# A change to a kernel

A Trainium2 kernel in raw Bass. Each change is traced through the code before it is run; then its result is given, and at the end why.

## The inputs

From the reference program:

~~~python
kernel_name = 'mk_decoder_preln_d1_seqx_r4_6d44ad'
~~~

The reference program's inputs, by name, type and shape:

~~~text
x: float32 [8, 512, 512]
ctx_1024: float32 [8, 64, 256]
mask_BxS2_bf1: bool [8, 64]
L0_attn_Wq: float32 [16, 512, 32]
L0_attn_bq: float32 [16, 32]
L0_attn_Wk: float32 [16, 512, 32]
L0_attn_bk: float32 [16, 32]
L0_attn_Wv: float32 [16, 512, 32]
L0_attn_bv: float32 [16, 32]
L0_attn_Wo: float32 [512, 512]
L0_attn_bo: float32 [512]
L0_xattn_Wq: float32 [512, 2048]
L0_xattn_Wk: float32 [256, 1024]
L0_xattn_Wv: float32 [256, 1024]
L0_xattn_Wo: float32 [2048, 512]
L0_ffn_A: float32 [8, 64, 512]
L0_ffn_Bw: float32 [8, 512, 64]
L0_ffn_Wg: float32 [8, 512]
~~~

## The kernel

This version passes the check below. Parts that the changes do not touch are left out, as marked.

~~~python
import concourse.bass as bass
from concourse import mybir
from concourse.alu_op_type import AluOpType as ALU
from contextlib import ExitStack
F32 = mybir.dt.float32
F32R = mybir.dt.float32r
F16 = mybir.dt.float16
BF16 = mybir.dt.bfloat16
U8 = mybir.dt.uint8
ACT = mybir.ActivationFunctionType
AX = mybir.AxisListType.X
P = 128
B, T, D = 8, 512, 512
TT = T // P
KT = D // P
H, HD = 16, D // 16
QUADS = H * HD // P
HQ = H // QUADS
XH, XG, XD = 16, 8, 128
S = 64
DC = 256
CT = DC // P
E, R = 8, 64
# ... lines 24 to 28 left out
def product(nc, out, lhs, rhs, start, stop):
    pairs = [(lhs[0], rhs[0]), (lhs[0], rhs[1]), (lhs[1], rhs[0])]
    for n, (a, b) in enumerate(pairs):
        last = nc.tensor.matmul(out, a, b, start=start and n == 0, stop=stop and n == 2)
    return last
def wait_all(engine, *waits):
# ... lines 35 to 41 stand in the diff
    COLS = KV + 2 * HH * D
    USES, BANKS = 2 + HH * KT + BP * HH, 6
    assert USES % BANKS == 0
    BS = B * S
    with ExitStack() as ctx:
        def sb(name, shape, dt):
            return ctx.enter_context(nc.sbuf_tensor("c_" + name, shape, dt))
        def sem(name):
            return ctx.enter_context(nc.semaphore("c_" + name))
        c_raw = sb("c_raw", [P, CT, BS], F32)
        c_hi, c_lo = (sb(f"c_{n}", [P, CT, BS], F32R) for n in ("hi", "lo"))
        w_raw = sb("w_raw", [P, 2, COLS], F32)
        w_hi, w_lo = (sb(f"w_{n}", [P, 2, COLS], F32R) for n in ("hi", "lo"))
        kv_hi, kv_lo = (sb(f"kv_{n}", [P, 2, 2, BS], F32R) for n in ("hi", "lo"))
        ws_raw = sb("ws_raw", [P, 2, 4 * D], F32)
        ws_hi, ws_lo = self_split
        stats = sb("stats", [P, TT, 6], F32)
        moments = sb("moments", [P, TT, 2], F32)
        var_eps, rstd, minus_half = (sb(n, [P, TT], F32) for n in ("var_eps", "rstd", "minus_half"))
        m_out = sb("m_out", [P, B, KT, HH, S], F32)
        bank = [ctx.enter_context(nc.psum_tensor(f"c_bank{n}", [P, 512], F32)) for n in range(BANKS)]
# ... lines 63 to 73 left out
        x_loaded, stats_ready, moments_ready, var_ready = sem("x_loaded"), sem("stats_ready"), sem("moments_ready"), sem("var_ready")
# ... lines 75 to 83 left out
        def _(sp):
            sp.dma_start(c_raw[:, :, :], ctx_t).then_inc(ctx_loaded, 16)
            sp.dma_start(w_raw[:, 0, 0:KV], w_group[0, :, 0:KV]).then_inc(kv0_loaded, 16)
            sp.dma_start(w_raw[:, 0, KV:], w_group[0, :, KV:]).then_inc(w_loaded[0], 16)
            def load_self(k):
                sp.dma_start(ws_raw[:, k % 2, :], w_self[:, k, :]).then_inc(ws_loaded[k % 2], 16)
# ... lines 90 to 96 stand in the diff
                wait_all(sp, (m_by_act, n * 4 + 4), (m_by_dve, n * 4 + 4))
                sp.dma_start(m_dram[:, :, bass.ds(n, 1), :].rearrange("b p g m -> p b (g m)"),
                             m_out[:, :, :, :, :].rearrange("p b t h s -> p b (t h s)")).then_inc(m_stored, 16)
                wait_all(sp, (vw_by_act, n * 4 + 4), (vw_by_dve, n * 4 + 4))
                rows = vw_dram[:, :, bass.ds(n, 1), :].rearrange("(bp b2) (h s) g e -> b2 h s bp (g e)", b2=2, h=HH)
                for b2 in range(2):
                    for h in range(HH):
                        sp.dma_start(rows[b2, h], vw_out[b2 * S:(b2 + 1) * S, :, h, :]).then_inc(vw_stored, 16)
            sp.sem_inc(m_stored, 16)
            sp.sem_inc(vw_stored, 64)
# ... lines 107 to 179 left out
        def _(dve):
# ... lines 181 to 192 left out
            def group(n, par, self_tile=None):
# ... lines 194 to 206 left out
                dve.wait_ge(vw_stored, n * 64 + 64)
                for u in range(3 + HH * KT, USES, 2):
                    bp, h = divmod(u - 2 - HH * KT, HH)
                    dve.wait_ge(bank_full, n * USES + u + 1)
                    nc.vector.tensor_copy(vw_out[:, bp, h, :], bank[u % BANKS][:, :]).then_inc(vw_by_dve, 1)
            with dve.Fori(0, XG // 2 - 1) as i:
                for par in range(2):
# ... lines 214 to 220 stand in the diff
            dve.wait_ge(moments_ready, TT)
            nc.vector.tensor_scalar(var_eps[:, :], moments[:, :, 1], EPS, None, ALU.add).then_inc(var_ready, 1)
# ... lines 223 to 229 stand in the diff
        def _(pe):
            pe.wait_ge(ctx_lo_ready, 1)
            def group(n, par, first):
                if first:
# ... lines 234 to 236 left out
                def drained(u):
                    before, m = (u - BANKS, n) if u >= BANKS else (u - BANKS + USES, n - 1)
                    if u < BANKS and first:
                        return
                    if before < 2:
                        pe.wait_ge(kv_lo_ready, m * 2 + before + 1)
                    elif before < 2 + HH * KT:
                        pe.wait_ge((m_by_act, m_by_dve)[before % 2], m * 4 + (before - 2) // 2 + 1)
                    else:
                        pe.wait_ge((vw_by_act, vw_by_dve)[before % 2], m * 4 + (before - 2 - HH * KT) // 2 + 1)
# ... lines 247 to 271 left out
def units_of_batch():
    out = []
    for q in range(QUADS):
        for i in range(TT):
            step = max(1, TT // (i + 1)) if i < 2 else 1
            step = min(step, HQ)
            for j in range(0, HQ, step):
# ... lines 279 to 308 stand in the diff
        def pb(name):
            return ctx.enter_context(nc.psum_tensor("a_" + name, [P, 512], F32))
        def sem(name):
            return ctx.enter_context(nc.semaphore("a_" + name))
        w_hi, w_lo = self_split
        bias = sb("bias", [P, 3, QUADS], F32)
        bias_q = sb("bias_q", [P, QUADS], F32)
        bo_all = sb("bo_all", [P, D], F32)
        ident_bf = sb("ident_bf", [P, P], BF16)
        causal = sb("causal", [P, P], F32)
        causal_bf = sb("causal_bf", [P, P], BF16)
        minus_half = sb("minus_half", [P, TT], F32)
        x_res = sb("x_res", [P, TT, D], F32)
        stats = sb("stats", [P, TT, 6], F32)
        moments = sb("moments", [P, TT, 2], F32)
        beat = sb("beat", [P, TT], F32)
        var_eps = sb("var_eps", [P, TT], F32)
        rstd = sb("rstd", [P, TT], F32)
        xt_hi, xt_lo = (sb(f"xt_{n}", [P, KT, T], F32R) for n in ("hi", "lo"))
        yt_hi, yt_lo = (sb(f"yt_{n}", [P, QUADS, T], F32R) for n in ("hi", "lo"))
        qk = [sb(f"qk{n}", [P, 4, T], F32R) for n in range(2)]
        Q_LO, Q_HI, K_HI, K_LO = range(4)
        stack = [sb(f"stack{n}", [3 * HD, 2, HQ, T], F32R) for n in range(2)]
        v_rest = sb("v_rest", [P, 2, D], F32)
        v = sb("v", [P, TT, H, 3, HD], BF16)
# ... lines 334 to 340 stand in the diff
        gemm = [pb(f"gemm{n}") for n in range(2)]
        score = [pb(f"score{n}") for n in range(2)]
        turned = [pb(f"turned{n}") for n in range(2)]
        out_y = [pb(f"out_y{n}") for n in range(2)]
        small_loaded, consts_pool, consts_ready = sem("small_loaded"), sem("consts_pool"), sem("consts_ready")
        x_loaded, x_res_loaded, x_res_ready = sem("x_loaded"), sem("x_res_loaded"), sem("x_res_ready")
        var_ready, rstd_ready, xn_ready = sem("var_ready"), sem("rstd_ready"), sem("xn_ready")
        gemm_full, gemm_drained = sem("gemm_full"), sem("gemm_drained")
# ... lines 349 to 351 left out
        v1_ready, v2_ready, v_ready = sem("v1_ready"), sem("v2_ready"), sem("v_ready")
        score_full, max_ready, probs_ready = sem("score_full"), sem("max_ready"), sem("probs_ready")
        turned_full, pt_hi_ready, pt_ready = sem("turned_full"), sem("pt_hi_ready"), sem("pt_ready")
        y_full, y_summed, y_ready = sem("y_full"), sem("y_summed"), sem("y_ready")
        yt_hi_ready = sem("yt_hi_ready")
        x1_stored = sem("x1_stored")
# ... lines 358 to 452 stand in the diff
            nc.gpsimd.memset(minus_half[:, :], -0.5).then_inc(consts_pool, 1)
            pool.wait_ge(consts_pool, 2)
            nc.gpsimd.affine_select(out=causal[:, :], in_=causal[:, :], compare_op=ALU.is_ge, fill=MASKED,
                                    base=0, pattern=[[-1, P]], channel_multiplier=1).then_inc(consts_pool, 1)
            pool.wait_ge(small_loaded, 32)
            def reciprocal_deviation(b):
                pool.wait_ge(var_ready, b)
                nc.gpsimd.tensor_tensor(rstd[:, :], var_eps[:, :], minus_half[:, :], ALU.pow).then_inc(rstd_ready, 1)
# ... lines 461 to 469 stand in the diff
                                            y_sum[:, g % 2, :].rearrange("p (h d) -> p h d", h=HQ),
                                            y_rec[:, g % 2, :].unsqueeze(2).to_broadcast([P, HQ, HD]),
                                            ALU.mult).then_inc(y_ready, 1)
# ... lines 473 to 554 stand in the diff
                nc.vector.bn_aggr(moments[:, t, :], stats[:, t, :]).then_inc(moments_ready, 1)
            def ln_variance(b):
                dve.wait_ge(moments_ready, 2 * TT * b)
# ... lines 558 to 573 stand in the diff
                    q, part = divmod(n, 2)
                    dve.wait_ge(qk_hi_ready, (b * QUADS + q) * 2 + part + 1)
                    ins = nc.vector.scalar_tensor_tensor(qk[q % 2][:, (Q_LO, K_LO)[part], :], bank[:, :],
                                                         bias_q[:, q:q + 1] if part == 0 else bias[:, 1, q:q + 1],
# ... lines 578 to 670 stand in the diff
                elif kind == "v":
                    half, pair = divmod(n, 2)
                    t, k4 = divmod(k, KT)
                    col, tok = WV + half * D // 2, (pair * 2 + t) * P
# ... lines 675 to 748 stand in the diff
    PAIRS = HS // P
    MW = XG * KT * 2 * S
    assert MW == XG * D and MW == KT * 2 * D
    def neighbour(b, t, d):
        bb, tt = b + (t + d) // TT, (t + d) % TT
        if isinstance(b, int) and not 0 <= bb < B:
            return None
        return bb, tt, bb * TT + tt
    with ExitStack() as ctx:
        def sb(name, shape, dt):
            return ctx.enter_context(nc.sbuf_tensor("b_" + name, shape, dt))
        def pb(name, shape=(P, 512)):
            return ctx.enter_context(nc.psum_tensor("b_" + name, list(shape), F32))
        def sem(name):
            return ctx.enter_context(nc.semaphore("b_" + name))
        vw_raw = sb("vw_raw", [P, MW], F32)
        m_hi, m_lo = ([sb(f"m{p}_{n}", [P, MW], F32R) for p in range(2)] for n in ("hi", "lo"))
        vw_hi, vw_lo = (sb(f"vw_{n}", [P, MW], F32R) for n in ("hi", "lo"))
        we_hi, we_lo = (sb(f"we_{n}", [P, KT, 2 * D], F32R) for n in ("hi", "lo"))
        wg_raw = sb("wg_raw", [P, KT, E], F32)
        wg = sb("wg", [P, KT, 2, E], F32R)
        ident = sb("ident", [P, P], F32)
# ... lines 771 to 781 left out
        xt2_hi, xt2_lo = (sb(f"xt2_{n}", [P, KT, P], F32R) for n in ("hi", "lo"))
        xt3_hi, xt3_lo = (sb(f"xt3_{n}", [P, KT, P], F32R) for n in ("hi", "lo"))
        row_max = sb("row_max", [P, XH], F32)
# ... lines 785 to 787 left out
        probs = sb("probs", [P, XH, S], F32)
        pt_hi, pt_lo = (sb(f"pt_{n}", [P, PAIRS, P], F32R) for n in ("hi", "lo"))
# ... lines 790 to 800 left out
        ht_hi, ht_lo = (sb(f"ht_{n}", [P, KT, P], F32R) for n in ("hi", "lo"))
        turn = [pb(f"turn{n}") for n in range(3)]
        score = pb("score", (P, 2, 512))
# ... lines 804 to 817 left out
        stats_ready = {k: sem(f"stats{k}_ready") for k in (2, 3)}
# ... lines 819 to 821 left out
        xn_ready = {k: sem(f"xn{k}_ready") for k in (2, 3)}
# ... lines 823 to 825 left out
        pt_full, pt_hi_ready, pt_ready = sem("pt_full"), sem("pt_hi_ready"), sem("pt_ready")
        score_full, masked, max_ready, shifted, exp_ready = sem("score_full"), sem("masked"), sem("max_ready"), sem("shifted"), sem("exp_ready")
        sum_ready, inv_ready, scale_ready, probs_ready = sem("sum_ready"), sem("inv_ready"), sem("scale_ready"), sem("probs_ready")
# ... lines 829 to 1252 left out
def build(nc, x, mask, w_group, ctx_t, w_self, bias_self, bo, w_experts, w_gate, out):
    m_dram = nc.dram_tensor("m_dram", [B, P, XG, KT * 2 * S], F32, kind="Internal").ap()
    vw_dram = nc.dram_tensor("vw_dram", [B, P, XG, D], F32, kind="Internal").ap()
    x1_dram = nc.dram_tensor("x1_dram", [B, T, D], F32, kind="Internal").ap()
    with ExitStack() as ctx:
        shared = ctx.enter_context(nc.sbuf_tensor("shared", [P, XG * D], F32))
# ... lines 1259 to 1269 stand in the diff
    import numpy as np
    import concourse.bacc as bacc
    from concourse.bass_utils import run_bass_kernel_spmd
    def rows(a):
        return a.reshape(-1, P, a.shape[-1]).transpose(1, 0, 2)
    heads = [np.asarray(w).transpose(1, 0, 2).reshape(D, H * HD) for w in (L0_attn_Wq, L0_attn_Wk, L0_attn_Wv)]
    w_self = rows(np.concatenate(heads + [np.asarray(L0_attn_Wo)], axis=1))
    bias_self = np.stack([np.asarray(v).reshape(QUADS, P).T for v in (L0_attn_bq, L0_attn_bk, L0_attn_bv)], axis=1)
# ... lines 1278 to 1280 left out
    w_group = np.concatenate([wk, wv, wq, wo], axis=2)
    ctx_t = rows(np.asarray(ctx_1024).reshape(B * S, DC).T)
# ... lines 1283 to 1295 left out
~~~

## The check

Each version is built for the chip and then run in the instruction-level simulator with its race detector on. The run must end, and the outputs must be finite and agree with the reference within bounds. A version can fail by a data race, a semaphore race, a deadlock, NaN or inf, wrong values, a read of memory that it has not written, or a refusal by the build. The simulator fills memory that was never written with NaN and refuses most reads of bytes that still belong to an earlier tile.

## Change 1, to the kernel above

~~~diff
--- before.py
+++ after.py
@@ -35,7 +35,7 @@
     values = [v if isinstance(v, int) else engine.snap(v) for _, v in waits]
     for (sem, _), v in zip(waits, values):
         engine.wait_ge(sem, v)
-def cross_products(nc, w_group, ctx_t, m_dram, vw_dram, w_self, self_split, x, x_in, xn, ident, vw_out, vw_stored):
+def cross_products(nc, w_group, ctx_t, m_dram, vw_dram, w_self, self_split, x, xn, ident, vw_out, vw_stored):
     HH = XH // XG
     BP = B // 2
     KV = 2 * CT * XD
@@ -90,7 +90,7 @@
             load_self(0)
             sp.dma_start(w_raw[:, 1, :], w_group[1]).then_inc(w_loaded[1], 16)
             load_self(1)
-            sp.dma_start(x_in[:, :, :], x[0].rearrange("(t p) c -> p t c", p=P)).then_inc(x_loaded, 16)
+            sp.dma_start(xn[:, :, :], x[0].rearrange("(t p) c -> p t c", p=P)).then_inc(x_loaded, 16)
             sp.wait_ge(ws_lo_ready, 2)
             load_self(2)
             def store(n, par):
@@ -214,7 +214,7 @@
                     group(i * 2 + par, par)
             dve.wait_ge(x_loaded, 16)
             for t in range(TT):
-                nc.vector.bn_stats(stats[:, t, :], x_in[:, t, :]).then_inc(stats_ready, 1)
+                nc.vector.bn_stats(stats[:, t, :], xn[:, t, :]).then_inc(stats_ready, 1)
             dve.wait_ge(stats_ready, TT)
             for t in range(TT):
                 nc.vector.bn_aggr(moments[:, t, :], stats[:, t, :]).then_inc(moments_ready, 1)
@@ -223,7 +223,7 @@
             group(XG - 2, 0, 1)
             dve.wait_ge(rstd_ready, 1)
             for t in range(TT):
-                nc.vector.tensor_scalar(xn[:, t, :], x_in[:, t, :], moments[:, t, 0:1], rstd[:, t:t + 1], ALU.subtract, ALU.mult)
+                nc.vector.tensor_scalar(xn[:, t, :], xn[:, t, :], moments[:, t, 0:1], rstd[:, t:t + 1], ALU.subtract, ALU.mult)
             group(XG - 1, 1, 2)
             split_self(3)
         @block.tensor
@@ -279,30 +279,54 @@
                 out.append((q, i, list(range(j, j + step))))
     return out
 STEPS = {"xt": 1, "yt": 1, "qk": KT, "v": 2 * KT, "o": KT}
-def beside_units(uses):
-    units = len(units_of_batch()) // 2
-    passes = {"xt": 8, "yt": 8, "qk": 3, "v": 1.5, "o": 3}
-    steps = [(kind, n, k) for kind, n in uses for k in range(STEPS[kind])]
-    out, done, total = [[] for _ in range(units)], 0, sum(passes[kind] for kind, _, _ in steps)
-    unit, completed = 0, -1
-    for kind, n, k in steps:
-        unit = max(unit, int(done / total * (units - 1)))
-        if k == STEPS[kind] - 1:
-            unit = max(unit, completed + 1)
-            completed = unit
-        out[unit].append((kind, n, k))
-        done += passes[kind]
-    assert not out[-1]
+TURNED_FROM = [2, 3, 9, 4]
+LENGTH = {"xt": 2, "yt": 2, "qk": 3, "v": 1.5, "o": 3}
+def beside_pairs(uses, pairs, front, length):
+    out, filled = [[] for _ in range(pairs)], []
+    rest = length - sum(LENGTH[kind] * STEPS[kind] for _, kind, _ in uses[:front])
+    done, pair = 0, 0
+    for at, (b, kind, n) in enumerate(uses):
+        for k in range(STEPS[kind]):
+            if at < front:
+                pair = at
+            else:
+                pair = max(pair, front + int(done / rest * (pairs - front)), filled[at - 2] + 1 if at > 1 else 0)
+                pair = max(pair, TURNED_FROM[n]) if kind == "yt" else pair
+                done += LENGTH[kind]
+            out[pair].append(((b, kind, n), k))
+        filled.append(pair)
     return out
-def self_attention(nc, x, self_split, bias_self, bo, x1_dram, x_in, xn, ident, vw_stored, m_dram, m_raw):
+def self_attention(nc, x, self_split, bias_self, bo, x1_dram, xn, ident, vw_stored, m_dram, m_raw):
     UNITS = units_of_batch()
     NU = len(UNITS)
     PQ = NU // QUADS
-    HU = NU // 2
+    NP = NU // 2
     GROUPS = QUADS * TT
     V3 = 3 * HD
     WQ, WK, WV, WO = (n * D for n in range(4))
     ENDS = [q * TT + i if heads[-1] == HQ - 1 else None for q, i, heads in UNITS]
+    AHEAD = [(0, "xt", k) for k in range(KT)] + [(0, *u) for u in (("qk", 0), ("qk", 1), ("v", 0), ("v", 1), ("qk", 2))]
+    def early(b):
+        ends = [(b - 1, "yt", 3)] + [(b - 1, "o", t) for t in range(TT)]
+        return [(b, *u) for u in (("qk", 3), ("v", 2), ("v", 3), ("qk", 4), ("qk", 5))] + (ends if b else [])
+    def late(b):
+        more = b + 1 < B
+        uses = [(b, "qk", 6), (b, "qk", 7)] + [(b + 1, "xt", k) for k in range(KT)] * more
+        uses += [(b + 1, "qk", 0), (b + 1, "qk", 1)] * more + [(b, "yt", 0), (b, "yt", 1)]
+        return uses + [(b + 1, "v", 0), (b + 1, "v", 1), (b + 1, "qk", 2)] * more + [(b, "yt", 2)]
+    LAST = [(B - 1, "yt", 3)] + [(B - 1, "o", t) for t in range(TT)]
+    def length(uses):
+        return sum(LENGTH[kind] * STEPS[kind] for _, kind, _ in uses)
+    BESIDE = [steps for b in range(B) for steps in (*beside_pairs(early(b), NP // 2, 1, length(early(1))),
+                                                    *beside_pairs(late(b), NP // 2, 2, length(late(0))))]
+    USES = AHEAD + [use for b in range(B) for use in early(b) + late(b)] + LAST
+    NUMBER = {use: u for u, use in enumerate(USES)}
+    FILLED = [[use for use, k in steps if k == STEPS[use[1]] - 1] for steps in BESIDE]
+    def pairs_filling(use):
+        return [g for g, uses in enumerate(FILLED) if use in uses][0]
+    for b in range(B):
+        assert all(2 * (pairs_filling((b, "qk", n)) + 2) >= b * NU + (n // 2 - 1) * PQ for n in (5, 7))
+        assert all(pairs_filling((b, "v", n)) >= b * NP + 1 for n in (2, 3))
     with ExitStack() as ctx:
         def sb(name, shape, dt):
             return ctx.enter_context(nc.sbuf_tensor("a_" + name, shape, dt))
@@ -334,7 +358,7 @@
         neg_max = sb("neg_max", [P, GROUPS * HQ], F32)
         sums = sb("sums", [P, GROUPS * HQ], F32)
         probs = sb("probs", [P, 2, T], F32)
-        pt_hi, pt_lo = (sb(f"pt_{n}", [P, 2, T], F16) for n in ("hi", "lo"))
+        pt_hi, pt_lo = (sb(f"pt_{n}", [P, 4, T], F16) for n in ("hi", "lo"))
         y_sum = sb("y_sum", [P, 2, P], F32)
         y_rec = sb("y_rec", [P, 2, HQ], F32)
         y = sb("y", [P, TT, D], F32)
@@ -358,95 +382,61 @@
         stats_ready, moments_ready = sem("stats_ready"), sem("moments_ready")
         m_loaded = sem("m_loaded")
         block = ctx.enter_context(nc.Block())
-        LATE = ([("xt", k) for k in range(KT)] + [("yt", 0), ("yt", 1), ("qk", 0), ("qk", 1), ("v", 0), ("v", 1),
-                                                  ("yt", 2), ("qk", 2), ("qk", 3)])
-        EARLY = [("v", 2), ("v", 3), ("yt", 3), ("qk", 4), ("qk", 5)] + [("o", t) for t in range(TT)] + [("qk", 6), ("qk", 7)]
-        AHEAD = [("xt", k) for k in range(KT)] + [("qk", 0), ("qk", 1), ("v", 0), ("v", 1), ("qk", 2), ("qk", 3)]
-        late, early = beside_units(LATE), beside_units(EARLY)
-        def only(steps, wanted):
-            return [[step for step in unit if wanted(step[0])] for unit in steps]
-        BESIDE = {"first": only(early, lambda kind: kind not in ("yt", "o")), "late": late, "early": early,
-                  "last": only(late, lambda kind: kind == "yt")}
-        def completed(steps):
-            return [(kind, n) for unit in steps for kind, n, k in unit if k == STEPS[kind] - 1]
-        USES = {"first": AHEAD + completed(BESIDE["first"]), "loop": completed(late) + completed(early),
-                "last": completed(BESIDE["last"]) + [("yt", 3)] + [("o", t) for t in range(TT)]}
-        FIRST, G_ALL = len(USES["first"]), len(USES["loop"])
-        assert G_ALL % 2 == 0 and FIRST % 2 == 0
-        for steps in (late, early):
-            ends = [m for m, unit in enumerate(steps) for kind, n, k in unit if kind == "qk" and n % 2 and k == KT - 1]
-            assert all(m + 1 + 1 >= (j + 1) * PQ - 1 for j, m in enumerate(ends))
-        def use_of(it, kind, n):
-            table = "first" if it is None else "last" if isinstance(it, int) and it == B - 1 else "loop"
-            u = USES[table].index((kind, n))
-            return (u if it is None else it * G_ALL + FIRST + u), gemm[u % 2]
+        TAIL_BANK = {LAST[0]: turned[0], LAST[3]: score[0], LAST[4]: score[1]}
+        for t in range(2):
+            TAIL_BANK[LAST[1 + t]] = gemm[(NUMBER[B - 1, "yt", 2] + 1 + t) % 2]
+        def bank_of(use):
+            return TAIL_BANK[use] if use in TAIL_BANK else gemm[NUMBER[use] % 2]
         def drained(use):
-            return use + 3
+            return NUMBER[use] + 1
         def values(u, part):
             half, pair = divmod(u, 2)
             return v[:, pair * 2:pair * 2 + 2, half * H // 2:(half + 1) * H // 2, part, :]
         def rest(u):
             return v_rest[:, u % 2, :].rearrange("p (t h d) -> p t h d", t=2, d=HD)
-        def next_batch(it):
-            return 0 if it is None else it + 1
-        def unit_at(b, n):
-            d = -1 if n < 0 else n // NU
-            if isinstance(b, int) and not 0 <= b + d < B:
-                return None
-            return b + d, n - d * NU
-        def halves(engine, half):
-            half(0, 0, None, BESIDE["first"], True)
-            with engine.Fori(0, B - 2) as b:
-                half(b, HU, b, BESIDE["late"], True)
-                half(b + 1, 0, b, BESIDE["early"], True)
-            half(B - 2, HU, B - 2, BESIDE["late"], False)
-            half(B - 1, 0, B - 2, BESIDE["early"], False)
-            half(B - 1, HU, B - 1, BESIDE["last"], False)
+        def pair_units(g):
+            return (2 * g, 2 * g + 1) if 0 <= g < B * NP else ()
         STACK_DMAS = 16 * 3 * HQ
         @block.sync
         def _(sp):
             def load_x(b):
-                sp.dma_start(x_in[:, :, :], x[bass.ds(b, 1)].rearrange("b (t p) c -> p (b t) c", p=P)).then_inc(x_loaded, 16)
-            def stack_quad(b, q, it):
-                sp.wait_ge(gemm_drained, drained(use_of(it, "qk", 2 * q + 1)[0]))
+                sp.dma_start(xn[:, :, :], x[b].rearrange("(t p) c -> p t c", p=P)).then_inc(x_loaded, 16)
+            def stack_quad(b, q):
+                sp.wait_ge(gemm_drained, drained((b, "qk", 2 * q + 1)))
                 st = stack[q % 2]
                 for j in range(HQ):
                     rows = slice(j * HD, (j + 1) * HD)
                     for r, (of_q, of_k) in enumerate([(Q_HI, K_HI), (Q_HI, K_LO), (Q_LO, K_HI)]):
                         sp.dma_start(raw(st[r * HD:(r + 1) * HD, :, j, :]),
                                      raw(qk[q % 2][rows, of_q:of_k + 1:of_k - of_q, :])).then_inc(stacked[q % 2], 16)
-            def store_x1(it):
+            def store_x1(b):
                 for t in range(TT):
-                    sp.wait_ge(gemm_drained, drained(use_of(it, "o", t)[0]))
-                    sp.dma_start(x1_dram[bass.ds(it, 1), t * P:(t + 1) * P, :].rearrange("b p c -> p (b c)"),
-                                 x_res[:, t, :]).then_inc(x1_stored, 16)
-            def half(b, n0, it, beside, more):
-                if n0:
-                    if more:
-                        sp.wait_ge(xn_ready, (b + 1) * TT)
-                        load_x(b + 2)
-                    sp.wait_ge(x1_stored, b * TT * 16 + 16)
-                    sp.dma_start(x_res[:, :, :], x[bass.ds(b, 1)].rearrange("b (t p) c -> p (b t) c", p=P)).then_inc(x_res_loaded, 16)
-                    if not (isinstance(b, int) and b == B - 1):
-                        stack_quad(b + 1, 0, it)
-                        stack_quad(b + 1, 1, it)
-                else:
-                    stack_quad(b, 2, it)
-                    if it is not None:
-                        store_x1(it)
-                    stack_quad(b, 3, it)
+                    sp.wait_ge(gemm_drained, drained((b, "o", t)))
+                    sp.dma_start(x1_dram[b, t * P:(t + 1) * P, :], x_res[:, t, :]).then_inc(x1_stored, 16)
             sp.dma_start(bias[:, :, :], bias_self).then_inc(small_loaded, 16)
             sp.dma_start(bo_all[:, :], bo.to_broadcast([P, D])).then_inc(small_loaded, 16)
-            sp.sem_inc(x1_stored, 16)
+            sp.wait_ge(gemm_drained, drained((0, "xt", KT - 1)))
             load_x(1)
-            stack_quad(0, 0, None)
-            stack_quad(0, 1, None)
-            halves(sp, half)
+            stack_quad(0, 0)
+            for b in range(B):
+                stack_quad(b, 1)
+                stack_quad(b, 2)
+                if b:
+                    store_x1(b - 1)
+                stack_quad(b, 3)
+                if b:
+                    sp.wait_ge(x1_stored, b * TT * 16)
+                sp.dma_start(x_res[:, :, :], x[b].rearrange("(t p) c -> p t c", p=P)).then_inc(x_res_loaded, 16)
+                if b + 2 < B:
+                    sp.wait_ge(gemm_drained, drained((b + 1, "xt", KT - 1)))
+                    load_x(b + 2)
+                if b + 1 < B:
+                    stack_quad(b + 1, 0)
             sp.wait_ge(vw_stored, XG * 64 + 64)
             sp.dma_start(m_raw, m_dram[0].rearrange("p g m -> p (g m)")).then_inc(m_loaded, 16)
             store_x1(B - 1)
             sp.wait_ge(m_loaded, 16)
-            sp.wait_ge(x1_stored, B * TT * 16 + 16)
+            sp.wait_ge(x1_stored, B * TT * 16)
         @block.gpsimd
         def _(pool):
             nc.gpsimd.memset(causal[:, :], 0.0).then_inc(consts_pool, 1)
@@ -461,9 +451,10 @@
             def values_third(b, u):
                 pool.wait_ge(v2_ready, b * 4 + u + 1)
                 nc.gpsimd.tensor_tensor(values(u, 2), rest(u), values(u, 1), ALU.subtract).then_inc(v_ready, 1)
-            def half(b, n0, it, beside, more):
-                g0 = GROUPS // 2 if n0 else 0
-                for g in range(g0, g0 + GROUPS // 2):
+            values_third(0, 0)
+            values_third(0, 1)
+            for b in range(B):
+                for g in range(GROUPS):
                     q, i = divmod(g, TT)
                     pool.wait_ge(y_summed, b * GROUPS + g + 1)
                     nc.gpsimd.tensor_tensor(y[:, i, q * P:(q + 1) * P].rearrange("p (h d) -> p h d", h=HQ),
@@ -473,82 +464,78 @@
                     if g == 1:
                         values_third(b, 2)
                         values_third(b, 3)
-                    if g == 2 and more:
+                    if g == 2 and b + 1 < B:
                         reciprocal_deviation(b + 1)
                     if g == 2 * TT + 2:
                         pool.wait_ge(x_res_loaded, b * 16 + 16)
                         nc.gpsimd.tensor_tensor(x_res[:, :, :], x_res[:, :, :], bo_all[:, :].unsqueeze(1).to_broadcast([P, TT, D]),
                                                 ALU.add).then_inc(x_res_ready, 1)
-                    if g in (3 * TT + 1, 3 * TT + 2) and not (isinstance(b, int) and b == B - 1):
+                    if g in (3 * TT + 1, 3 * TT + 2) and b + 1 < B:
                         values_third(b + 1, g - 3 * TT - 1)
-            values_third(0, 0)
-            values_third(0, 1)
-            halves(pool, half)
         @block.scalar
         def _(act):
-            def high_part(it, kind, n):
-                use, bank = use_of(it, kind, n)
-                act.wait_ge(gemm_full, use + 1)
+            def high_part(use):
+                b, kind, n = use
+                bank = bank_of(use)
+                act.wait_ge(gemm_full, NUMBER[use] + 1)
                 if kind == "xt":
                     nc.scalar.activation(xt_hi[:, n, :], bank[:, :], ACT.Copy).then_inc(xt_hi_ready, 1)
                 elif kind == "yt":
                     nc.scalar.activation(yt_hi[:, n, :], bank[:, :], ACT.Identity, bias=bias[:, 2, n:n + 1]).then_inc(yt_hi_ready, 1)
                 elif kind == "qk":
                     q, part = divmod(n, 2)
-                    b = next_batch(it)
-                    if part == 0 and not (it is None and q < 2):
+                    if part == 0 and b * 2 + q // 2:
                         act.wait_ge(stacked[q % 2], (b * 2 + q // 2) * STACK_DMAS)
                     nc.scalar.activation(qk[q % 2][:, (Q_HI, K_HI)[part], :], bank[:, :], ACT.Identity,
                                          bias=bias_q[:, q:q + 1] if part == 0 else bias[:, 1, q:q + 1]).then_inc(qk_hi_ready, 1)
                 elif kind == "v":
                     nc.scalar.activation(values(n, 0), bank[:, :].rearrange("p (t h d) -> p t h d", t=2, d=HD),
                                          ACT.Copy).then_inc(v1_ready, 1)
-            def values_second(it, n):
-                act.wait_ge(gemm_drained, drained(use_of(it, "v", n)[0]))
-                nc.scalar.activation(values(n, 1), rest(n), ACT.Copy).then_inc(v2_ready, 1)
-            def exps(b, n):
-                q, i, heads = UNITS[n]
+            def values_second(use):
+                act.wait_ge(gemm_drained, drained(use))
+                nc.scalar.activation(values(use[2], 1), rest(use[2]), ACT.Copy).then_inc(v2_ready, 1)
+            def exps(s):
+                q, i, heads = UNITS[s % NU]
                 width = (i + 1) * P
-                act.wait_ge(max_ready, b * NU + n + 1)
+                act.wait_ge(max_ready, s + 1)
                 for k, j in enumerate(heads):
                     c = (q * TT + i) * HQ + j
-                    ins = nc.scalar.activation(probs[:, n % 2, k * width:(k + 1) * width],
-                                               score[n % 2][:, k * width:(k + 1) * width], ACT.Exp,
+                    ins = nc.scalar.activation(probs[:, s % 2, k * width:(k + 1) * width],
+                                               score[s % 2][:, k * width:(k + 1) * width], ACT.Exp,
                                                bias=neg_max[:, c:c + 1], accum_out=sums[:, c:c + 1])
                 ins.then_inc(probs_ready, 1)
-            def probs_hi(b, n):
-                q, i, heads = UNITS[n]
+            def probs_hi(s):
+                q, i, heads = UNITS[s % NU]
                 width = (i + 1) * P * len(heads)
-                act.wait_ge(turned_full, b * NU + n + 1)
-                nc.scalar.activation(pt_hi[:, n % 2, 0:width], turned[n % 2][:, 0:width], ACT.Copy).then_inc(pt_hi_ready, 1)
-            def half(b, n0, it, beside, more):
-                for m in range(HU):
-                    exps(b, n0 + m)
-                    if unit_at(b, n0 + m - 1):
-                        probs_hi(*unit_at(b, n0 + m - 1))
-                    for kind, n in completed(beside[max(0, m - 1):m]):
-                        high_part(it, kind, n)
-                    for kind, n in completed(beside[max(0, m - 2):max(0, m - 1)]):
-                        if kind == "v":
-                            values_second(it, n)
-            for kind, n in AHEAD:
-                if (kind, n) == ("qk", 0):
+                act.wait_ge(turned_full, s + 1)
+                nc.scalar.activation(pt_hi[:, s % 4, 0:width], turned[s % 2][:, 0:width], ACT.Copy).then_inc(pt_hi_ready, 1)
+            for use in AHEAD:
+                if use[1:] == ("qk", 0):
                     act.wait_ge(consts_ready, 3)
-                high_part(None, kind, n)
-                if kind == "v":
-                    values_second(None, n)
-            halves(act, half)
-            probs_hi(B - 1, NU - 1)
-            high_part(B - 1, "yt", 3)
+                high_part(use)
+                if use[1] == "v":
+                    values_second(use)
+            for s in pair_units(0):
+                exps(s)
+            for g in range(B * NP):
+                for s in pair_units(g):
+                    probs_hi(s)
+                for use in FILLED[g - 1] if g else []:
+                    if use[1] == "v":
+                        values_second(use)
+                for s in pair_units(g + 1):
+                    exps(s)
+                for use in FILLED[g]:
+                    high_part(use)
+            high_part(LAST[0])
         @block.vector
         def _(dve):
-            dve.sem_inc(gemm_drained, 2)
             nc.vector.tensor_copy(ident_bf[:, :], ident[:, :]).then_inc(consts_ready, 1)
             dve.wait_ge(consts_pool, 3)
             nc.vector.tensor_copy(causal_bf[:, :], causal[:, :]).then_inc(consts_ready, 1)
             def ln_stats(b, t):
                 dve.wait_ge(x_loaded, b * 16)
-                nc.vector.bn_stats(stats[:, t, :], x_in[:, t, :]).then_inc(stats_ready, 1)
+                nc.vector.bn_stats(stats[:, t, :], xn[:, t, :]).then_inc(stats_ready, 1)
             def ln_moments(b, t):
                 dve.wait_ge(stats_ready, (b - 1) * TT + t + 1)
                 nc.vector.memset(beat[:, t:t + 1], 0.0).then_inc(moments_ready, 1)
@@ -558,16 +545,16 @@
                 nc.vector.tensor_scalar(var_eps[:, :], moments[:, :, 1], EPS, None, ALU.add).then_inc(var_ready, 1)
             def ln_normalise(b, t):
                 dve.wait_ge(rstd_ready, b)
-                nc.vector.tensor_scalar(xn[:, t, :], x_in[:, t, :], moments[:, t, 0:1], rstd[:, t:t + 1],
+                nc.vector.tensor_scalar(xn[:, t, :], xn[:, t, :], moments[:, t, 0:1], rstd[:, t:t + 1],
                                         ALU.subtract, ALU.mult).then_inc(xn_ready, 1)
-            def low_part(it, kind, n):
-                use, bank = use_of(it, kind, n)
-                b = next_batch(it)
+            def low_part(use):
+                b, kind, n = use
+                bank = bank_of(use)
                 if kind == "xt":
                     dve.wait_ge(xt_hi_ready, b * KT + n + 1)
                     ins = nc.vector.tensor_tensor(xt_lo[:, n, :], bank[:, :], raw(xt_hi[:, n, :]), ALU.subtract)
                 elif kind == "yt":
-                    dve.wait_ge(yt_hi_ready, it * QUADS + n + 1)
+                    dve.wait_ge(yt_hi_ready, b * QUADS + n + 1)
                     ins = nc.vector.scalar_tensor_tensor(yt_lo[:, n, :], bank[:, :], bias[:, 2, n:n + 1], raw(yt_hi[:, n, :]),
                                                          ALU.add, ALU.subtract)
                 elif kind == "qk":
@@ -578,93 +565,91 @@
                                                          raw(qk[q % 2][:, (Q_HI, K_HI)[part], :]), ALU.add, ALU.subtract)
                 elif kind == "v":
                     dve.wait_ge(v1_ready, b * 4 + n + 1)
-                    if not (it is None and n < 2):
+                    if b * 4 + n > 1:
                         dve.wait_ge(v_ready, b * 4 + n - 1)
                     ins = nc.vector.tensor_tensor(rest(n), bank[:, :].rearrange("p (t h d) -> p t h d", t=2, d=HD),
                                                   values(n, 0), ALU.subtract)
                 else:
                     if n == 0:
-                        dve.wait_ge(x_res_ready, it + 1)
-                    dve.wait_ge(gemm_full, use + 1)
+                        dve.wait_ge(x_res_ready, b + 1)
+                    dve.wait_ge(gemm_full, NUMBER[use] + 1)
                     ins = nc.vector.tensor_tensor(x_res[:, n, :], bank[:, :], x_res[:, n, :], ALU.add)
                 ins.then_inc(gemm_drained, 1)
-            def row_max(b, n):
-                q, i, heads = UNITS[n]
+            def row_max(s):
+                q, i, heads = UNITS[s % NU]
                 width, k = (i + 1) * P, len(heads)
                 c = (q * TT + i) * HQ + heads[0]
-                dve.wait_ge(score_full, b * NU + n + 1)
-                nc.vector.tensor_reduce(neg_max[:, c:c + k], score[n % 2][:, 0:k * width].rearrange("p (h s) -> p h s", h=k),
+                dve.wait_ge(score_full, s + 1)
+                nc.vector.tensor_reduce(neg_max[:, c:c + k], score[s % 2][:, 0:k * width].rearrange("p (h s) -> p h s", h=k),
                                         AX, ALU.max, negate=True).then_inc(max_ready, 1)
-            def probs_lo(b, n):
-                q, i, heads = UNITS[n]
+            def probs_lo(s):
+                q, i, heads = UNITS[s % NU]
                 width = (i + 1) * P * len(heads)
-                dve.wait_ge(pt_hi_ready, b * NU + n + 1)
-                nc.vector.tensor_tensor(pt_lo[:, n % 2, 0:width], turned[n % 2][:, 0:width], pt_hi[:, n % 2, 0:width],
+                dve.wait_ge(pt_hi_ready, s + 1)
+                nc.vector.tensor_tensor(pt_lo[:, s % 4, 0:width], turned[s % 2][:, 0:width], pt_hi[:, s % 4, 0:width],
                                         ALU.subtract).then_inc(pt_ready, 1)
-            def outputs(b, n):
-                g = ENDS[n]
+            def outputs(s):
+                b, g = s // NU, ENDS[s % NU]
                 if g is None:
                     return
                 dve.wait_ge(y_full, b * GROUPS + g + 1)
-                if not (isinstance(b, int) and b == 0 and g < 2):
+                if b * GROUPS + g > 1:
                     dve.wait_ge(y_ready, b * GROUPS + g - 1)
                 nc.vector.reciprocal(y_rec[:, g % 2, :], sums[:, g * HQ:(g + 1) * HQ])
                 nc.vector.tensor_reduce(y_sum[:, g % 2, :].rearrange("p (h d) -> p h d", h=HQ),
                                         out_y[g % 2][:, 0:HQ * V3].rearrange("p (h k d) -> p h d k", h=HQ, k=3),
                                         AX, ALU.add).then_inc(y_summed, 1)
-            def half(b, n0, it, beside, more):
-                for m in range(HU):
-                    if unit_at(b, n0 + m - 1):
-                        probs_lo(*unit_at(b, n0 + m - 1))
-                    for kind, n in completed(beside[max(0, m - 1):m]):
-                        low_part(it, kind, n)
-                    if unit_at(b, n0 + m - 2):
-                        outputs(*unit_at(b, n0 + m - 2))
-                    if unit_at(b, n0 + m + 2):
-                        row_max(*unit_at(b, n0 + m + 2))
-                    if n0 == 0 and more:
-                        if TT <= m < 2 * TT:
-                            ln_stats(b + 1, m - TT)
-                        if TT < m <= 2 * TT:
-                            ln_moments(b + 1, m - 1 - TT)
-                        if m == 2 * TT + 1:
-                            ln_variance(b + 1)
-                        if m >= HU - TT:
-                            ln_normalise(b + 1, m - (HU - TT))
-            for kind, n in AHEAD:
-                if (kind, n) == ("qk", 0):
+            for use in AHEAD:
+                if use[1:] == ("qk", 0):
                     dve.wait_ge(small_loaded, 32)
                     nc.vector.tensor_scalar(bias_q[:, :], bias[:, 0, :], HD ** -0.5, None, ALU.mult).then_inc(consts_ready, 1)
                     dve.wait_ge(consts_ready, 3)
-                low_part(None, kind, n)
-            row_max(0, 0)
-            row_max(0, 1)
-            halves(dve, half)
-            probs_lo(B - 1, NU - 1)
-            for n in (NU - 2, NU - 1):
-                outputs(B - 1, n)
-            low_part(B - 1, "yt", 3)
-            for t in range(TT):
-                low_part(B - 1, "o", t)
+                low_part(use)
+            for s in pair_units(0):
+                row_max(s)
+            for g in range(B * NP):
+                b, at = divmod(g, NP)
+                for s in pair_units(g - 2):
+                    outputs(s)
+                for s in pair_units(g + 1):
+                    row_max(s)
+                for s in pair_units(g):
+                    probs_lo(s)
+                for use in FILLED[g]:
+                    low_part(use)
+                if b + 1 < B:
+                    if at < TT:
+                        ln_stats(b + 1, at)
+                    if 1 <= at <= TT:
+                        ln_moments(b + 1, at - 1)
+                    if at == TT + 1:
+                        ln_variance(b + 1)
+                    if NP // 2 - TT <= at < NP // 2:
+                        ln_normalise(b + 1, at - (NP // 2 - TT))
+            for g in (B * NP - 2, B * NP - 1):
+                for s in pair_units(g):
+                    outputs(s)
+            for use in LAST:
+                low_part(use)
         @block.tensor
         def _(pe):
-            def step_of_product(it, kind, n, k):
-                use, out = use_of(it, kind, n)
+            def step_of_product(use, k):
+                b, kind, n = use
+                u, out = NUMBER[use], bank_of(use)
                 if k == 0:
-                    if kind == "xt" and it is not None:
-                        pe.wait_ge(xn_ready, (it + 1) * TT)
+                    if kind == "xt" and b:
+                        pe.wait_ge(xn_ready, b * TT)
                     if kind == "yt":
-                        pe.wait_ge(y_ready, it * GROUPS + (n + 1) * TT)
-                    if (kind, n) == ("o", 0):
-                        pe.wait_ge(gemm_drained, drained(use_of(it, "yt", QUADS - 1)[0]))
-                    pe.wait_ge(gemm_drained, drained(use - 2))
+                        pe.wait_ge(y_ready, b * GROUPS + (n + 1) * TT)
+                    if u > 1 and use not in TAIL_BANK:
+                        pe.wait_ge(gemm_drained, drained(USES[u - 2]))
                 if kind in ("xt", "yt"):
                     for t in range(TT):
                         last = nc.tensor.transpose(out[:, t * P:(t + 1) * P], (xn if kind == "xt" else y)[:, t, n * P:(n + 1) * P],
                                                    ident[:, :])
                 elif kind == "qk":
                     if n == 0:
-                        pe.wait_ge(gemm_drained, drained(use_of(it, "xt", k)[0]))
+                        pe.wait_ge(gemm_drained, drained((b, "xt", k)))
                     col = (WQ, WK)[n % 2] + n // 2 * P
                     last = product(nc, out[:, :], [w[:, k, col:col + P] for w in (w_hi, w_lo)],
                                    [xt[:, k, :] for xt in (xt_hi, xt_lo)], k == 0, k == KT - 1)
@@ -675,74 +660,93 @@
                     last = product(nc, out[:, t * D // 2:(t + 1) * D // 2], [xt[:, k4, tok:tok + P] for xt in (xt_hi, xt_lo)],
                                    [w[:, k4, col:col + D // 2] for w in (w_hi, w_lo)], k4 == 0, k4 == KT - 1)
                 else:
+                    if n == 0 or use in LAST:
+                        pe.wait_ge(gemm_drained, drained((b, "yt", k)))
                     last = product(nc, out[:, :], [yt[:, k, n * P:(n + 1) * P] for yt in (yt_hi, yt_lo)],
                                    [w[:, k, WO:WO + D] for w in (w_hi, w_lo)], k == 0, k == KT - 1)
                 if k == STEPS[kind] - 1:
                     last.then_inc(gemm_full, 1)
-            def whole_product(it, kind, n):
-                for k in range(STEPS[kind]):
-                    step_of_product(it, kind, n, k)
-            def scores(b, n):
+            def whole_product(use):
+                for k in range(STEPS[use[1]]):
+                    step_of_product(use, k)
+            def scores(s):
+                b, n = divmod(s, NU)
                 q, i, heads = UNITS[n]
                 if n % PQ == 0:
                     pe.wait_ge(stacked[q % 2], (b * 2 + q // 2 + 1) * STACK_DMAS)
+                if s > 1:
+                    pe.wait_ge(probs_ready, s - 1)
                 width = (i + 1) * P
                 st = stack[q % 2]
                 for k, j in enumerate(heads):
                     at = k * width
-                    nc.tensor.matmul(score[n % 2][:, at:at + width], st[:, 0, j, i * P:(i + 1) * P], st[:, 1, j, 0:width],
+                    nc.tensor.matmul(score[s % 2][:, at:at + width], st[:, 0, j, i * P:(i + 1) * P], st[:, 1, j, 0:width],
                                      start=k == 0, stop=False)
-                for k, j in enumerate(heads):
+            def mask(s):
+                q, i, heads = UNITS[s % NU]
+                width = (i + 1) * P
+                for k in range(len(heads)):
                     at = k * width
-                    last = nc.tensor.matmul(score[n % 2][:, at + i * P:at + width], ident_bf[:, :], causal_bf[:, :],
+                    last = nc.tensor.matmul(score[s % 2][:, at + i * P:at + width], ident_bf[:, :], causal_bf[:, :],
                                             start=False, stop=k == len(heads) - 1)
                 last.then_inc(score_full, 1)
-            def turn(b, n):
-                q, i, heads = UNITS[n]
-                pe.wait_ge(probs_ready, b * NU + n + 1)
+            def turn(s):
+                q, i, heads = UNITS[s % NU]
+                pe.wait_ge(probs_ready, s + 1)
+                if s > 1:
+                    pe.wait_ge(pt_ready, s - 1)
                 for c in range((i + 1) * len(heads)):
-                    last = nc.tensor.transpose(turned[n % 2][:, c * P:(c + 1) * P], probs[:, n % 2, c * P:(c + 1) * P],
+                    last = nc.tensor.transpose(turned[s % 2][:, c * P:(c + 1) * P], probs[:, s % 2, c * P:(c + 1) * P],
                                                ident[:, :])
                 last.then_inc(turned_full, 1)
-            def weigh(b, n):
+            def weigh(s):
+                b, n = divmod(s, NU)
                 q, i, heads = UNITS[n]
                 g = q * TT + i
-                pe.wait_ge(pt_ready, b * NU + n + 1)
+                pe.wait_ge(pt_ready, s + 1)
                 if heads[0] == 0:
-                    if not (isinstance(b, int) and b == 0 and g < 2):
+                    if b * GROUPS + g > 1:
                         pe.wait_ge(y_summed, b * GROUPS + g - 1)
                     if q % 2 == 0 and i % 2 == 0:
                         pe.wait_ge(v_ready, b * 4 + q + i // 2 + 1)
                 for k, j in enumerate(heads):
                     at = j * V3
-                    for s in range(i + 1):
-                        c = (k * (i + 1) + s) * P
-                        val = v[:, s, q * HQ + j, :, :].rearrange("p k d -> p (k d)")
-                        nc.tensor.matmul(out_y[g % 2][:, at:at + V3], pt_hi[:, n % 2, c:c + P], val,
-                                         start=s == 0, stop=False)
-                        last = nc.tensor.matmul(out_y[g % 2][:, at:at + 2 * HD], pt_lo[:, n % 2, c:c + P], val[:, 0:2 * HD],
-                                                start=False, stop=s == i)
+                    for t in range(i + 1):
+                        c = (k * (i + 1) + t) * P
+                        val = v[:, t, q * HQ + j, :, :].rearrange("p k d -> p (k d)")
+                        nc.tensor.matmul(out_y[g % 2][:, at:at + V3], pt_hi[:, s % 4, c:c + P], val,
+                                         start=t == 0, stop=False)
+                        last = nc.tensor.matmul(out_y[g % 2][:, at:at + 2 * HD], pt_lo[:, s % 4, c:c + P], val[:, 0:2 * HD],
+                                                start=False, stop=t == i)
                 if ENDS[n] is not None:
                     last.then_inc(y_full, 1)
-            def half(b, n0, it, beside, more):
-                for m in range(HU):
-                    turn(b, n0 + m)
-                    for step in beside[m]:
-                        step_of_product(it, *step)
-                    if unit_at(b, n0 + m + 2):
-                        scores(*unit_at(b, n0 + m + 2))
-                    if unit_at(b, n0 + m - 1):
-                        weigh(*unit_at(b, n0 + m - 1))
             for use in AHEAD:
-                whole_product(None, *use)
+                whole_product(use)
             pe.wait_ge(consts_ready, 3)
-            scores(0, 0)
-            scores(0, 1)
-            halves(pe, half)
-            weigh(B - 1, NU - 1)
-            whole_product(B - 1, "yt", 3)
-            for t in range(TT):
-                whole_product(B - 1, "o", t)
+            for s in pair_units(0):
+                scores(s)
+            for s in pair_units(0):
+                mask(s)
+            for g in range(B * NP):
+                for s in pair_units(g):
+                    turn(s)
+                for s in pair_units(g + 1):
+                    scores(s)
+                for s in pair_units(g + 1):
+                    mask(s)
+                for step in BESIDE[g]:
+                    step_of_product(*step)
+                for s in pair_units(g - 1):
+                    weigh(s)
+            for s in pair_units(B * NP - 1):
+                weigh(s)
+            pe.wait_ge(gemm_drained, drained((B - 1, "yt", 2)))
+            for use in LAST[1:]:
+                for k in range(KT - 1):
+                    step_of_product(use, k)
+            whole_product(LAST[0])
+            for use in LAST[1:]:
+                step_of_product(use, KT - 1)
 def cross_attention_and_experts(nc, x1_dram, m_raw, m_dram, vw_dram, mask, w_experts, w_gate, out):
     HS = XH * S
     HALF = XG // 2
@@ -1259,11 +1263,11 @@
         vw_stored = ctx.enter_context(nc.semaphore("vw_stored"))
         with ExitStack() as inner:
             self_split = [inner.enter_context(nc.sbuf_tensor(f"w_self_{n}", [P, KT, 4 * D], F32R)) for n in ("hi", "lo")]
-            x_in, xn = (inner.enter_context(nc.sbuf_tensor(n, [P, TT, D], F32)) for n in ("x_in", "xn"))
+            xn = inner.enter_context(nc.sbuf_tensor("xn", [P, TT, D], F32))
             ident = inner.enter_context(nc.sbuf_tensor("ident", [P, P], F32))
             vw_out = shared[:, :].rearrange("p (b h e) -> p b h e", b=B // 2, h=XH // XG)
-            cross_products(nc, w_group, ctx_t, m_dram, vw_dram, w_self, self_split, x, x_in, xn, ident, vw_out, vw_stored)
-            self_attention(nc, x, self_split, bias_self, bo, x1_dram, x_in, xn, ident, vw_stored, m_dram, shared[:, :])
+            cross_products(nc, w_group, ctx_t, m_dram, vw_dram, w_self, self_split, x, xn, ident, vw_out, vw_stored)
+            self_attention(nc, x, self_split, bias_self, bo, x1_dram, xn, ident, vw_stored, m_dram, shared[:, :])
         cross_attention_and_experts(nc, x1_dram, shared, m_dram, vw_dram, mask, w_experts, w_gate, out)
 def kernel(x, ctx_1024, mask_BxS2_bf1, L0_attn_Wq, L0_attn_bq, L0_attn_Wk, L0_attn_bk, L0_attn_Wv, L0_attn_bv, L0_attn_Wo,
            L0_attn_bo, L0_xattn_Wq, L0_xattn_Wk, L0_xattn_Wv, L0_xattn_Wo, L0_ffn_A, L0_ffn_Bw, L0_ffn_Wg):
~~~

### Trace

1. The hunks, in order.
- `cross_products`: drops `x_in`. Layer-norm input is loaded into `xn`, and `bn_stats` and the normalising `tensor_scalar` read `xn`.
- `beside_pairs`, `TURNED_FROM`, `LENGTH`, `USES`, `NUMBER`, `BESIDE`, `FILLED`: a global schedule over pairs of units, with asserts.
- `pt_hi`, `pt_lo`: 2 slots become 4.
- `TAIL_BANK`, `drained(use) = NUMBER + 1`: the initial `sem_inc`s on `gemm_drained` and `x1_stored` go.
- SP: `load_x` into `xn`, new order of stacks, stores and loads.
- Pool: plain loop over `b`, same work per group.
- ACT, DVE, PE: loops over pairs `g`; `scores` split from `mask`; a new tail. The build drops `x_in`.

2. Sizes. Per quad the units are 1+2+4+4 = 11, so `NU`=44, `PQ`=11, `NP`=22, and there are 176 pairs. Space: `x_in` frees 8192 B per partition and `pt_*` adds 4096 B, so the total falls.

3. Schedule of `early(b)`: 11 pairs, `rest` = 110-12 = 98. Filled pairs are qk3:0, v2:2, v3:3, qk4:4, qk5:5, yt3:5, o0:7, o1:8, o2:9, o3:10. For `late(b)`, `rest`=74: qk6:0, qk7:1, xt0,1:2, xt2,3:3, qk0:4, qk1:5, yt0:5, yt1:6, v0:7, v1:9, qk2:10, yt2:10. The last batch has yt0:2, yt1:3, yt2:9. No index reaches 11. Asserts: qk5 gives 2·7=14 ≥ 11; qk7 gives 2·14=28 ≥ 22; v2 gives 2 ≥ 1. They hold.

4. Gemm banks. `pe.wait_ge(gemm_drained, drained(USES[u - 2]))` guards each reuse outside the tail. Can it block for ever? Use u-2 is always filled at least one pair earlier: `filled[at - 2] + 1` inside a list, and at the seams qk3 needs qk2 (previous pair), v2 needs yt2, qk6 needs o2, qk7 needs o3. DVE drains in `USES` order because `pair` never falls, so the count NUMBER+1 is exact without the old offset of 2. AHEAD has no wait for u=0,1, and those banks are fresh.

5. In-place `xn`. `bn_stats` of b+1 runs at pairs 0 to 3, and `ln_variance` at pair 5 waits for 2·TT·b moments. Normalise runs at 7 to 10 after `rstd_ready`. It reads and writes identical elements. PE transposes xt at late pair 2 after `xn_ready >= b*TT`. Can `load_x(b + 2)` overwrite `xn` early? SP waits for `drained((b + 1, "xt", KT - 1))`, which follows DVE, ACT and the PE `gemm_full`; the Trainium skill says matmuls complete in program order, so all four transposes are finished. The first `load_x(1)` waits likewise for xt3 of batch 0. In `cross_products`, `stats_ready >= TT` stands between the `bn_stats` reads and the overwrite.

6. Stacks. `stack[q%2]` is rewritten after both qk parts drain. Are old scores finished? At the fill pair g, PE has issued scores up to unit 2(g+2)-1. qk5: units to 13, quad 0 ends at 10. qk7: to 27, quad 1 ends at 21. qk1 of b+1 at pair 16: to 35, quad 2 ends at 32. qk3 at pair 22(b+1): the previous batch is finished. The first consumers are quad 1 at iteration 4, quad 2 at 10, quad 3 at 15 and next quad 0 at 21; the fills are at 0, 5, 12 and 16. SP order 1, 2, store, 3, x_res, load_x, 0 follows the drain order, with `store_x1(b-1)` ready by pair 10. `qk` slots are guarded by the `stacked` wait; `b * 2 + q // 2` is zero only for the two fresh slots.

7. Pair pipeline. PE turns pair g, scores and masks g+1, does BESIDE, weighs g-1. ACT does `probs_hi(g)`, then `exps(g+1)`; DVE does outputs(g-2), `row_max(g+1)`, `probs_lo(g)`, low parts. `turn(g)` needs exps(g) from ACT iteration g-1 and `pt_ready` s-1 from DVE iteration g-1. `row_max(g+1)` needs scores issued after `turn(g)` alone. No cycle appears. Score bank reuse waits `probs_ready >= s-1`, exactly s-2 exponentiated, with its row maximum before it. `probs[s%2]` is rewritten only after `probs_hi` saw `turned_full`.

8. Four `pt` slots: does writing s destroy s-4 before it is weighed? For pair 10, `turned_full` comes from turn(10), issued after weigh(8) at the end of iteration 9. Slots are free. `probs_lo(s-4)` reading `pt_hi` is covered by the `pt_ready` wait before the turn.

9. Mask accumulation. The first score has `start=True` and clears the bank's bits; the others overwrite clear columns; masks with `start=False` add, as the Trainium skill's PSUM page describes. The next unit's scores go to the other bank, so delaying the masks clears nothing.

10. Values and outputs. v0 and v1 of b+1 fill at pairs 18 and 20, when heads 0-7 were finished by pair 10. v2 and v3 fill at 24 and 25, after weigh(21) in iteration 22. `v_rest` waits `v_ready` of u-2. Pool: group 13 is summed at DVE iteration 19 and `v2_ready` for v0 comes at ACT 19; group 14 at 21, v1's at ACT 21. The next weigh needs them at 23 and 24. Tightest output: unit 12 (group 5, pair 6) weighs at iteration 7 and needs group 3, from pair 5, which DVE sums first in iteration 7, after weigh(5) at 6. It closes.

11. y and o. yt0 needs group 3 (summed at 7), yt1 group 7 (12), yt2 group 11 (18), yt3 group 15 (23); they run at 16, 17, 21, 27, and in the last batch at 13, 14, 20, tail. `yt` buffers are rewritten at pair 16, after o3 of the previous batch at 10. o0 waits per k for yt k; later o's follow it. `x_res` is reloaded after `x1_stored >= b*64`, and Pool's wait at group 10 needs only qk7 drained at 12.

12. Tail. o0 and o1 use both gemm banks after yt2 drains; o2 and o3 use `score`, whose last reads precede `probs_ready` waited on by turn; yt3 uses `turned[0]`, whose last read precedes `pt_ready` waited on by weigh. The accumulations sit in distinct banks. `gemm_full` rises yt3, o0..o3, matching NUMBER. The k=3 steps wait for yt3 drained, which ACT and DVE supply after their loops.

13. Weighing. Every new wait has an earlier producer and every reused buffer a chain. The riskiest access is the DMA of the next x into `xn`, closed by the `drained((b + 1, "xt", KT - 1))` wait; next is the tail's reuse of the score banks, closed by `probs_ready`. The forecast is a pass, with some doubt left for the schedule's size and omitted lines.

Verdict before the run: it passes the check (chance of passing: 87 in 100).

### Result

The version passed the check.

## Why change 1 passed

A near version deadlocked:

~~~text
DeadlockException: Deadlock detected!
simulate(): machine quiescent with 40 timeline(s) still parked — deadlock:
  core 0 I-1023: parked on SemWait { wait: SyncWait { sync_type: semaphore, id: 139, ant_name: Some("a_gemm_drained"), wait_mode: sem_ge_imm, wait_value: Some(14), wait_reg: None }, receive_overhead_ns: 0 }
  core 0 I-1541: parked on SemWait { wait: SyncWait { sync_type: semaphore, id: 154, ant_name: Some("a_y_summed"), wait_mode: sem_ge_imm, wait_value: Some(8), wait_reg: None }, receive_overhead_ns: 35 }
[cut]
~~~

From that version to this one:

~~~diff
--- before.py
+++ after.py
@@ -280,8 +280,9 @@
     return out
 STEPS = {"xt": 1, "yt": 1, "qk": KT, "v": 2 * KT, "o": KT}
+TURNED_FROM = [2, 3, 9, 4]
 LENGTH = {"xt": 2, "yt": 2, "qk": 3, "v": 1.5, "o": 3}
-def beside_pairs(uses, pairs, front):
+def beside_pairs(uses, pairs, front, length):
     out, filled = [[] for _ in range(pairs)], []
-    rest = sum(LENGTH[kind] * STEPS[kind] for _, kind, _ in uses[front:])
+    rest = length - sum(LENGTH[kind] * STEPS[kind] for _, kind, _ in uses[:front])
     done, pair = 0, 0
     for at, (b, kind, n) in enumerate(uses):
@@ -291,4 +292,5 @@
             else:
                 pair = max(pair, front + int(done / rest * (pairs - front)), filled[at - 2] + 1 if at > 1 else 0)
+                pair = max(pair, TURNED_FROM[n]) if kind == "yt" else pair
                 done += LENGTH[kind]
             out[pair].append(((b, kind, n), k))
@@ -314,5 +316,8 @@
         return uses + [(b + 1, "v", 0), (b + 1, "v", 1), (b + 1, "qk", 2)] * more + [(b, "yt", 2)]
     LAST = [(B - 1, "yt", 3)] + [(B - 1, "o", t) for t in range(TT)]
-    BESIDE = [steps for b in range(B) for steps in (*beside_pairs(early(b), NP // 2, 1), *beside_pairs(late(b), NP // 2, 2))]
+    def length(uses):
+        return sum(LENGTH[kind] * STEPS[kind] for _, kind, _ in uses)
+    BESIDE = [steps for b in range(B) for steps in (*beside_pairs(early(b), NP // 2, 1, length(early(1))),
+                                                    *beside_pairs(late(b), NP // 2, 2, length(late(0))))]
     USES = AHEAD + [use for b in range(B) for use in early(b) + late(b)] + LAST
     NUMBER = {use: u for u, use in enumerate(USES)}
~~~

The weak point is batch 0. `early(0)` omits the `yt` and `o` uses, so its list is short.

The near version divided progress by the list's own length, `rest` = 48. The last step of qk5 then landed at pair 1 + int(45/48·10) = 10. PE at iteration 10 issues `scores` for pair 11, whose unit 22 opens quad 2 and waits on `stacked[0]`, before it reaches `BESIDE[10]`. SP's `stack_quad(0, 2)` waits for `drained((0, "qk", 5))`, which is NUMBER 13 + 1 = 14. That is the message's `a_gemm_drained` 14, likely SP. PE thus waits on copies that need a product it has not issued. `a_y_summed` 8 fits Pool at group 7, which ends in pair 10 and is weighed only in iteration 11.

`rest = length - ...` with `length(early(1))` = 110 makes `rest` 98 and puts qk5 at pair 5. PE then issues it well before iteration 10. The asserts bound only how early a fill may come, not how late.

The fixed length alone would pull the last batch's yt2 to late pair 3, before its group is summed. `TURNED_FROM` holds it at 9 (that variant was not run). The rule comes from the code: PE issues in order, so a product must precede the wait that depends on it.

On a chip. No chip run of this version is shown, and a pass in the simulator leaves that open.

The trace in hindsight. The forecast was right. Step 3's placement of qk5 at pair 5 and step 6's comparison of fills (0, 5, 12, 16) with first consumers (4, 10, 15, 21) decided it. Those are the margins the near version lost for quad 2. Step 7 alone would not have caught the near fault, because it left the `stacked` wait to step 6. The pass settles step 13's doubt about the schedule in the simulator, and no reused buffer raised a race. No step's verdict rested on left-out lines.

To carry over. When products are spread over an in-order engine by a computed schedule, recount the placement for the shortest list (first and last batch), and check each fill against its first consumer as well as against the last reader of its buffer.
